# A change to a kernel

A Trainium2 kernel in raw Bass. Each change is traced through the code before it is run; then its result is given, and at the end why.

## The inputs

From the reference program:

~~~python
kernel_name = 'mk_adaln_d1_jaxref_r4_392f64'
~~~

The reference program's inputs, by name, type and shape:

~~~text
L0_attn_x: float32 [8, 512, 256]
L0_attn_gamma_h: float32 [256]
L0_attn_wq_h: float32 [256, 512]
L0_attn_wkv_h: float32 [256, 1024]
L0_attn_wo_h: float32 [512, 256]
L0_attn_ln_g: float32 [256]
L0_attn_ln_b: float32 [256]
L0_attn_wqkv_l: float32 [256, 1536]
L0_attn_wo_l: float32 [512, 256]
L0_attn_rt_q: float32 [256]
L0_attn_rt_kv: float32 [256]
L0_ffn_W_fc: float32 [1024, 256]
L0_ffn_W_proj: float32 [256, 1024]
L0_c: float32 [8, 256]
L0_wmod: float32 [256, 1536]
~~~

## The kernel

This version passes the check below. Parts that the changes do not touch are left out, as marked.

~~~python
from contextlib import ExitStack
import numpy as np
import concourse.bass as bass
from concourse import mybir
F32 = mybir.dt.float32
F32R = mybir.dt.float32r
BF16 = mybir.dt.bfloat16
I32 = mybir.dt.int32
ALU = mybir.AluOpType
ACT = mybir.ActivationFunctionType
AX = mybir.AxisListType
P = 128
B, N, D = 8, 512, 256
H, DH = 8, 64
INNER = H * DH
W = 64
SEL = 256
F = 4 * D
STEPS = 5
T = N // P
KD = D // P
PAIRS = H // 2
# ... lines 23 to 26 left out
LIGHT = PAIRS * T
HEAVY = PAIRS * (SEL // P)
SLOTS = LIGHT + HEAVY
# ... lines 30 to 32 left out
SLOT_UNITS = {
# ... lines 34 to 39 left out
    6: [("K", 3)],
    7: [("HV", 0), ("Z3", 0), ("Z3", 1)],
    8: [("FC", 0), ("FC", 1)],
    9: [("HQ", 0), ("FC", 2), ("YA", 0)],
    10: [("FC", 3), ("YA", 1), ("SR", 0)],
    11: [("FC", 4), ("YA", 2)],
    12: [("FC", 5), ("YA", 3), ("HK", 0)],
    13: [("RK", 0), ("FC", 6), ("YA", 4), ("SR", 1)],
    14: [("FC", 7), ("YA", 5)],
    15: [("YA", 6), ("ZT", 0)],
    16: [("YA", 7), ("ZT", 1), ("RK", 1)],
    17: [("HQ", 1), ("HK", 1)],
    18: [("LO", 0), ("NQ", 0)],
    19: [("LO", 1), ("NK", 0)],
    20: [("LO", 2), ("NV", 0)],
    21: [("LO", 3), ("NQ", 1)],
# ... lines 56 to 71 stand in the diff
    "setup": [("SC", 0), ("MB", 0), ("MC", 0)] + [("MR", i) for i in range(3)],
    "start": [("ZT", 0), ("ZT", 1), ("SR", 0), ("NQ", 0), ("NK", 0), ("RK", 0), ("NV", 0), ("SR", 1), ("NV", 1),
              ("NQ", 1), ("NV", 2), ("RK", 1), ("NK", 1)],
# ... lines 75 to 81 stand in the diff
}
BANKED = {s: [u for u in units if u[0] != "YA"] for s, units in SEGMENTS.items()}
# ... lines 84 to 104 left out
    bank, before = i % BANKS, i // BANKS
# ... lines 106 to 114 left out
        half, f = divmod(i, FT)
# ... lines 116 to 118 left out
    half, k = divmod(i, KD)
    tiles = half_tiles(half if segment == "tail" else None)
    return k, tiles, slice(tiles.start * P, tiles.stop * P)
def half_tiles(half):
    return range(T) if half is None else range(half * T // 2, (half + 1) * T // 2)
# ... lines 124 to 130 left out
def adaln_block_kernel(nc, x, gamma_h, wq_h, wkv_h, wo_h, ln_g, ln_b, wqkv_l, wo_l, rt_q, rt_kv,
                       w_fc, w_proj, c, wmod, out):
    with ExitStack() as ctx:
        def sb(name, shape, dt=F32):
            return ctx.enter_context(nc.sbuf_tensor(name, shape, dt))
        def sem(name):
            return ctx.enter_context(nc.semaphore(name))
# ... lines 138 to 157 left out
        h1 = sb("h1", [P, T, D])
        hn = sb("hn", [P, T, D])
        bn6 = sb("bn6", [P, 3, T, 6])
        mv = sb("mv", [P, 3, T, 2])
        veps = sb("veps", [P, 4, T])
        rstd = sb("rstd", [P, 4, T])
# ... lines 164 to 168 left out
        xT = [t[:, :, W:W + N] for t in xT_ring]
# ... lines 170 to 180 left out
        probs = sb("probs", [P, T + 1, 2 * SEL])
        probsT = sb("probsT", [P, 512])
        row_min = sb("row_min", [P, 3, 2])
        row_sum = sb("row_sum", [P, 3, 2])
        row_inv = sb("row_inv", [P, 3, 2])
# ... lines 186 to 193 left out
        gate_a = sb("gate_a", [P, D])
        gate_b = sb("gate_b", [P, D])
# ... lines 196 to 203 stand in the diff
        lg = hid[:, 0, :].rearrange("p (a d) -> p a d", a=2)
        hid_square = hid[:, 2, :]
# ... lines 206 to 212 left out
        raw_wfc = [x2[:, :, :], spikes[:, :, :].rearrange("p a n -> p (a n)").rearrange("p (t d) -> p t d", t=T)]
        raw_wproj = [membrane[:, :, :].rearrange("p a n -> p (a n)"), lx[:, :, :].rearrange("p a n -> p (a n)")]
        silu = hn[0:B, 0:3, :]
        siluT = sb("siluT", [P, KD, B])
        silu_first = h1[:, 0, :].rearrange("p (k n) -> p k n", k=KD)
        mod_norm, mod_gate, gates, gates_abs = (v[0:B, i, :] for i in range(4))
        gates_sign = probsT[0:B, :]
        ps_scores = ctx.enter_context(nc.psum_tensor("ps_scores", [P, 2, 512], F32))
# ... lines 221 to 248 left out
        min_ready = sem("min_ready")
        exp_ready = sem("exp_ready")
        inv_ready = sem("inv_ready")
        probs_ready = sem("probs_ready")
        pT_ready = sem("pT_ready")
        pT_copied = sem("pT_copied")
        oT_ready = sem("oT_ready")
        oT_copied = sem("oT_copied")
# ... lines 257 to 270 left out
        xT_high = sem("xT_high")
# ... lines 272 to 278 left out
        lx_loaded = sem("lx_loaded")
        gate_a_loaded = sem("gate_a_loaded")
        gate_b_loaded = sem("gate_b_loaded")
        lx_ready = sem("lx_ready")
# ... lines 283 to 285 left out
        x2_ready = sem("x2_ready")
        d_chain = sem("d_chain")
        z3_ready = sem("z3_ready")
        h2_high = sem("h2_high")
# ... lines 290 to 299 left out
        final_ready = sem("final_ready")
        waits_passed = sem("waits_passed")
        out_stored = sem("out_stored")
        def wait_drained(eng, segment, b, *units):
            last = {}
            for u in sorted(units, key=BANKED[segment].index):
                bank, before = bank_use(segment, b, u)
                last[bank] = before + 1
            for bank, count in last.items():
                eng.wait_ge(drained[bank], count)
        def mlp_weight(part, unit):
            kind, i = unit
            if kind == "WF":
                return wfcT[part][:, i // 2, (i % 2) * 512:(i % 2 + 1) * 512]
            return wprojT[part][:, 2 * i:2 * i + 2, :].rearrange("p a n -> p (a n)")
        def low_made_of(segment, b, i):
# ... lines 316 to 321 stand in the diff
            squared, square = (hid_squared, hid_square[:, cols]) if low is hid_low else \
                (tail_squared, hid_square[:, N // 2:N])
            if segment == "tail" and i % 2 == 0:
                square = hid_square[:, 0:N // 2]
            wait_drained(eng, segment, b, ("FC", i))
            if segment == "tail" and i == 1:
                eng.wait_ge(hid_low, FT * (B - 1))
            elif segment == "tail" or i > 0:
                eng.wait_ge(low, count - 1)
            eng.tensor_tensor(square, hid_relu[:, i % 2, cols], hid_relu[:, i % 2, cols],
                              ALU.mult).then_inc(squared, 1)
            eng.wait_ge(squared, count)
            eng.wait_ge(hid_high, FT * (b - 1) + i + 1)
            eng.tensor_tensor(hid_parts[1][:, i % 2, cols], square, hid_parts[0][:, i % 2, cols].bitcast(F32),
                              ALU.subtract).then_inc(low, 1)
        def final(eng, n, half):
            sp2 = spikes[:, half, :].rearrange("p (t d) -> p t d", t=2)
            eng.wait_ge(gate_b_loaded, 16 * n + 16)
            eng.wait_ge(y_free, 2 * n + half + 3)
# ... lines 341 to 347 stand in the diff
        @block.sync
        def _(sp):
# ... lines 350 to 379 left out
            def mod_row(n, first, last):
                row = mod_rows[n:n + 1, first * D:last * D] if isinstance(n, int) else \
                    mod_rows[bass.ds(n, 1), first * D:last * D]
# ... lines 383 to 386 left out
            def load_sorted(segment, n):
                sp.wait_ge(scattered, 128 * n + 128)
                seal_waits(sp)
                if segment != "start":
                    wait_drained(sp, segment, n - 1, ("HT", 1))
                for r in range(2):
                    sp.dma_start(routed[:, r, :, :], sorted_rows[r][N - SEL:N, :].rearrange(
                        "(t p) d -> p t d", p=P)).then_inc(sorted_loaded, 16)
            def store(n, half):
# ... lines 396 to 404 stand in the diff
            def iteration(segment, b, first=False, last=False):
                if not last:
                    sp.wait_ge(xT_high, 2 * b + 2)
# ... lines 408 to 411 left out
                if not first:
                    sp.wait_ge(final_ready, 2 * b - 1)
                    sp.dma_start(gate_b[:, :], mod_row(b - 1, 3, 4)).then_inc(gate_b_loaded, 16)
                    store_ho(segment, b)
                sp.dma_start(gate_a[:, :], mod_row(b, 2, 3)).then_inc(gate_a_loaded, 16)
                if not first:
                    sp.wait_ge(x2_ready, b)
                else:
                    wait_drained(sp, segment, b, ("WP", 3))
# ... lines 421 to 426 stand in the diff
            load_sorted("start", 0)
            iteration("first", 0, first=True)
            for b in range(1, B - 1):
                iteration("loop", b)
# ... lines 431 to 437 stand in the diff
        @block.gpsimd
        def _(pool):
# ... lines 440 to 444 left out
            pool.affine_select(out=ident[:, :], in_=ident[:, :], compare_op=ALU.not_equal, fill=1.0, base=0,
                               pattern=[[-1, P]], channel_multiplier=1).then_inc(consts_made, 1)
            pool.affine_select(out=later[:, :], in_=later[:, :], compare_op=ALU.is_gt, fill=0.0, base=0,
                               pattern=[[1, P]], channel_multiplier=-1).then_inc(consts_made, 1)
            pool.memset(veps[:, :, :], 1.0).then_inc(final_ready, 1)
            pool.memset(probs[:, T - 1:T + 1, :], 0.0).then_inc(zeros_made, 1)
            pool.wait_ge(consts_made, 6)
            pool.wait_ge(final_ready, 1)
            def rstd_of(i, chain, count, tiles=range(T)):
                ts = slice(tiles.start, tiles.stop)
                pool.tensor_scalar(veps[:, i, ts], mv[:, i, ts, 1], 1e-5, 1.0, ALU.add, ALU.mult).then_inc(chain, 1)
# ... lines 456 to 461 left out
            def rstd2(n):
# ... lines 463 to 465 left out
                pool.tensor_tensor(musq[:, :], mv[:, 1, :, 0], mv[:, 1, :, 0], ALU.mult).then_inc(pool_chain, 1)
                pool.wait_ge(pool_chain, 5 * n + 3)
                pool.tensor_tensor(musq[:, :], musq[:, :], mv[:, 1, :, 1], ALU.add).then_inc(pool_chain, 1)
# ... lines 469 to 472 left out
                pool.tensor_tensor(rstd[:, 3, :], veps[:, 3, :], neg_half[:, :], ALU.pow).then_inc(norm_ready, 1)
            def norm_rows(segment, n):
                pool.wait_ge(h1_ready, n + 1)
                if segment == "loop":
                    wait_drained(pool, segment, n - 1, ("Z3", 1))
# ... lines 478 to 482 left out
            def scatter(segment, n, r, t):
                if t == 0:
                    wait_drained(pool, segment, n - 1, ("RK", r))
# ... lines 486 to 497 left out
            def gather(n, last, in_tail=False):
                pool.wait_ge(rank_saved, n + 1)
# ... lines 500 to 505 stand in the diff
                    pool.indirect_dma_start(out=gathered[:, t, :], out_offset=None, in_=routed_out,
                                            in_offset=bass.IndirectOffsetOnAxis(ap=rank_kept[:, t:t + 1], axis=0)
                                            ).then_inc(there, 16)
            def rstd3(n, half=None):
# ... lines 510 to 512 left out
                rstd_of(2, pool_chain3, count, half_tiles(half)).then_inc(rstd3_ready, 1)
            def low_part(segment, b, k):
                wait_drained(pool, segment, b, ("ZT", k))
                pool.wait_ge(xT_high, 2 * b + k + 3)
                pool.tensor_tensor(xT_ring[1][:, k, 0:W], full[:, k, N - W:N], xT_ring[0][:, k, 0:W].bitcast(F32),
                                   ALU.subtract)
# ... lines 519 to 525 stand in the diff
                kind, i = u
                if kind == "FC":
                    if segment != "tail" or i % 2 == 0:
                        square_low(pool, segment, b, i)
                elif kind == "ZT":
                    low_part(segment, b, i)
                elif kind == "LO":
                    add_x(segment, b, i)
            def iteration(segment, b, first=False, last=False):
                for s in range(SLOTS):
                    for u in slot_units(s, first, last):
                        unit(segment, b, u)
# ... lines 538 to 546 stand in the diff
                    if not last:
                        if s == 2:
# ... lines 549 to 557 left out
                if not first:
# ... lines 559 to 568 left out
                    scatter("start", 0, r, t)
            iteration("first", 0, first=True)
# ... lines 571 to 581 stand in the diff
            act.dma_start(ln_cols[:, 0, :], ln_g.rearrange("(k p) -> p k", p=P), allow_slow_non_contiguous=True).then_inc(small_loaded, 16)
            act.dma_start(ln_cols[:, 1, :], ln_b.rearrange("(k p) -> p k", p=P), allow_slow_non_contiguous=True).then_inc(small_loaded, 16)
            act.dma_start(gamma_cols[:, 0, :], gamma_h.rearrange("(k p) -> p k", p=P), allow_slow_non_contiguous=True).then_inc(small_loaded, 16)
            act.wait_ge(c_loaded, 16)
            act.activation(silu[:, 1, :], silu[:, 0, :], ACT.Exp, scale=-1.0).then_inc(exp_c, 1)
# ... lines 587 to 589 left out
            def drain(segment, b, unit):
                bank, before = bank_use(segment, b, unit)
                act.wait_ge(filled[bank], before + 1)
                return ps_unit[bank], drained[bank]
            def query(segment, b, unit):
                kind, i = unit
                ps, free = drain(segment, b, unit)
                dst = qT_r[:, 2 * i:2 * i + 2, :] if kind == "HQ" else qT[:, i % 2, :]
                src = ps[:, :].rearrange("p (a n) -> p a n", a=2) if kind == "HQ" else ps[:, :]
                act.activation(dst, src, ACT.Copy, scale=-SCALE).then_inc(free, 1)
            def unit(segment, b, u):
# ... lines 601 to 610 left out
                elif kind == "ZT":
# ... lines 612 to 617 left out
                    act.activation(full[:, i, :], ps[:, :], ACT.Identity, bias=ln_cols[:, 1, i:i + 1],
                                   scale=ln_cols[:, 0, i:i + 1]).then_inc(free, 1)
                elif kind == "Z3":
                    ps, free = drain(segment, b, u)
                    n = b - 1
                    act.wait_ge(xT_low, 2 * B if segment == "tail" else 2 * b + 2)
# ... lines 624 to 628 left out
                    k, _, cols = norm_tokens(segment, i)
                    act.activation(full[:, k, cols], ps[:, cols], ACT.Identity, bias=shift_b[:, k, col],
                                   scale=scale_b[:, k, col]).then_inc(free, 1)
# ... lines 632 to 639 left out
                elif kind == "HT":
                    ps, _ = drain(segment, b, u)
                    for k in range(KD):
                        ins = act.activation(hT[0][:, i, k, :], ps[:, k * SEL:(k + 1) * SEL], ACT.Identity,
                                             scale=gamma_cols[:, 1, k:k + 1])
                    ins.then_inc(hT_high, 1)
                elif kind == "FC":
# ... lines 647 to 652 left out
                    _, cols = chunk_tokens(segment, i)
                    act.activation(hid_relu[:, i % 2, cols], ps[:, cols], ACT.Relu).then_inc(free, 1)
                    wait_drained(act, segment, b, u)
                    if i >= 2 or segment == "tail" or segment == "last":
                        act.wait_ge(hid_used, n - 1)
                    act.activation(hid_parts[0][:, i % 2, cols], hid_relu[:, i % 2, cols],
# ... lines 659 to 663 left out
            def exp_step(n, s):
                act.wait_ge(min_ready, n + 1)
                if isinstance(n, int) and n == 0:
                    act.wait_ge(zero_rows_stored, 16)
                    act.wait_ge(zeros_made, 2)
                lo, hi = score_columns(s)
                base = 0 if s < LIGHT else SEL
# ... lines 671 to 685 stand in the diff
                if not (isinstance(n, int) and n == 0):
                    act.wait_ge(oT_ready, n)
                act.activation(probsT[:, :], ps_pT[:, :], ACT.Copy).then_inc(pT_copied, 1)
            def iteration(segment, b, first=False, last=False):
                for s in range(SLOTS):
                    n = SLOTS * b + s
# ... lines 692 to 704 stand in the diff
            exp_step(1, 1)
            normalize(0, 0)
            iteration("first", 0, first=True)
# ... lines 708 to 714 stand in the diff
        def _(pe):
            def fill(segment, b, unit):
                bank, before = bank_use(segment, b, unit)
# ... lines 718 to 727 left out
            def unit(segment, b, u):
# ... lines 729 to 737 left out
                if kind in ("Q", "K", "NQ", "NK"):
                    if u == ("NQ", 0):
                        pe.wait_ge(xT_high, 2 * b + 4)
# ... lines 741 to 754 left out
                elif kind in ("HQ", "HK"):
                    r = 0 if kind == "HQ" else 1
                    if i == 0:
                        pe.wait_ge(hT_high, 2 * b + 1 + r)
                        if bank_use(segment, b, u)[0] != bank_use(segment, b, ("HT", r))[0]:
                            wait_drained(pe, segment, b, ("HT", r))
                    w = wq_r if kind == "HQ" else wkv_r
                    for j in range(2):
                        c0 = (2 * i + j) * P
                        ins = split_product(ps[:, j * SEL:(j + 1) * SEL], lambda p, k, cc: w[p][:, k, cc],
                                            slice(c0, c0 + P), lambda p, k, cc: hT[p][:, r, k, cc], slice(0, SEL))
                elif kind == "HV":
# ... lines 767 to 778 stand in the diff
                elif kind == "ZT":
                    pe.wait_ge(z_ready, b + 2)
                    for t in range(T):
                        ins = pe.transpose(ps[:, t * P:(t + 1) * P], xa[:, t, i * P:(i + 1) * P], ident[:, :])
                elif kind == "Z3":
                    k, tiles, _ = norm_tokens(segment, i)
                    pe.wait_ge(z3_ready, b + (i // KD if segment == "tail" else 0))
                    for t in tiles:
                        ins = pe.transpose(ps[:, t * P:(t + 1) * P], gathered[:, t, k * P:(k + 1) * P], ident[:, :])
                elif kind == "WF":
# ... lines 789 to 791 left out
                elif kind == "WP":
# ... lines 793 to 802 left out
                elif kind == "RK":
# ... lines 804 to 809 left out
                elif kind == "FC":
                    if i == 0:
                        pe.wait_ge(h2_high, 2 * b)
                        pe.wait_ge(h2_low, 2 * b)
                    if i == FT:
                        pe.wait_ge(h2_high, 2 * b + KD)
# ... lines 816 to 822 stand in the diff
                f, tokens = chunk_tokens(segment, i)
                if i == 0:
# ... lines 825 to 827 left out
                for t in range(tokens.start // P, tokens.stop // P):
                    for j, (hi, wi) in enumerate(((0, 0), (0, 1), (1, 0))):
                        ins = pe.matmul(ps_y[t // 2][:, (t % 2) * D:(t % 2 + 1) * D],
                                        hid_parts[hi][:, i % 2, t * P:(t + 1) * P], wprojT[wi][:, f, :],
# ... lines 832 to 834 left out
            def scores(segment, b, n, s):
                if isinstance(n, int) and n == 0:
                    pe.wait_ge(masks_made, 2)
                else:
                    pe.wait_ge(exp_ready, n)
                heads = [slice(h * DH, (h + 1) * DH) for h in range(2)]
                if s < LIGHT:
                    p, m = divmod(s, T)
                    if s == 0:
                        wait_drained(pe, segment, b, ("NQ", 0), ("NK", 0))
                    if m == 0 and p > 1:
                        wait_drained(pe, segment, b, ("Q", p), ("K", p))
                    for w, h in ((0, 0), (1, 1), (1, 0), (0, 1)):
                        lo = W if m == 0 or w == 1 else 0
                        hi = SEL - W if m == T - 1 or w == 0 else SEL
                        first_key, query = m * P - W + lo, m * P + w * W
                        ins = pe.matmul(ps_scores[w * W:(w + 1) * W, h, lo:hi],
                                        qT[heads[h], p % 2, query:query + W],
                                        kT[heads[h], p % 2, first_key:first_key + hi - lo], start=True, stop=True)
                else:
                    p, j = divmod(s - LIGHT, SEL // P)
                    if j == 0 and p % 2 == 0:
                        wait_drained(pe, segment, b, ("HQ", p // 2), ("HK", p // 2))
                    for h in range(2):
                        ins = pe.matmul(ps_scores[:, h, SEL:2 * SEL], qT_r[heads[h], p, j * P:(j + 1) * P],
                                        kT_r[heads[h], p, :], start=True, stop=True)
                ins.then_inc(scores_ready, 1)
            def turn(n, s):
                pe.wait_ge(probs_ready, n + 1)
                if not (isinstance(n, int) and n == 0):
                    pe.wait_ge(pT_copied, n)
                for t in range(2):
                    for h in range(2):
                        ins = pe.transpose(ps_pT[:, (2 * t + h) * P:(2 * t + h + 1) * P],
                                           probs[:, probs_buffer(s), h * SEL + t * P:h * SEL + (t + 1) * P],
                                           ident[:, :])
                ins.then_inc(pT_ready, 1)
            def attend(segment, b, n, s):
                pe.wait_ge(pT_copied, n + 1)
                if not (isinstance(n, int) and n == 0):
                    pe.wait_ge(oT_copied, n)
                if s < LIGHT:
                    p, m = divmod(s, T)
                    values = [v[:, (m + t) % T, :] for t in range(2)]
                    if p == 0 and m == 2:
                        wait_drained(pe, segment, b, ("V", 3))
                else:
                    p, _ = divmod(s - LIGHT, SEL // P)
                    values = [v_r[:, t, :] for t in range(2)]
                    if s == LIGHT:
                        wait_drained(pe, segment, b, ("HV", 0), ("HV", 1))
                for t in range(2):
                    for h in range(2):
                        c0 = p * P + h * DH
                        ins = pe.matmul(ps_oT[h * DH:(h + 1) * DH, 0:P], values[t][:, c0:c0 + DH],
                                        probsT[:, (2 * t + h) * P:(2 * t + h + 1) * P],
                                        start=(t == 0), stop=(t == 1))
                ins.then_inc(oT_ready, 1)
            def iteration(segment, b, first=False, last=False):
# ... lines 894 to 905 stand in the diff
            pe.wait_ge(silu_ready, 1)
            ps, full_bank = fill("setup", 0, ("SC", 0))
# ... lines 908 to 929 left out
            for u in SEGMENTS["start"]:
                if u == ("NQ", 0):
                    pe.wait_ge(low_made, KD)
                    pe.wait_ge(wo_loaded, 32)
                unit("start", -1, u)
            scores("start", -1, 0, 0)
            scores("start", -1, 1, 1)
            wait_drained(pe, "start", -1, *PROJECTED_AHEAD)
            iteration("first", 0, first=True)
# ... lines 939 to 947 stand in the diff
                bank, before = bank_use(segment, b, unit)
                dve.wait_ge(filled[bank], before + 1)
                return ps_unit[bank], drained[bank]
            def stats1(n):
                dve.wait_ge(x_loaded, 16 * n + 16)
                for t in range(T):
                    ins = dve.bn_stats(bn6[:, 0, t, :], xa[:, t, :])
# ... lines 955 to 957 left out
                for t in range(T):
                    ins = dve.bn_aggr(mv[:, 0, t, :], bn6[:, 0, t, :])
# ... lines 960 to 1003 left out
            def compare(segment, n, r, tiles=range(T)):
                if tiles.start == 0:
                    wait_drained(dve, segment, n - 1, ("SR", r))
                    if r == 1:
                        wait_drained(dve, segment, n - 1, ("RK", 0))
# ... lines 1009 to 1017 left out
                if tiles.stop == T:
# ... lines 1019 to 1025 stand in the diff
                    dve.tensor_copy(xT_ring[0][:, k, 0:W], full[:, k, N - W:N])
                dve.tensor_copy(parts[0][:, k, cols], full[:, k, cols]).then_inc(highs, 1)
                if kind == "Z3":
                    dve.wait_ge(highs, KD * n + i + 1)
# ... lines 1030 to 1050 stand in the diff
                for t in half_tiles(half):
                    ins = dve.bn_aggr(mv[:, 2, t, :], bn6[:, 2, t, :])
                ins.then_inc(mv3_ready, 1)
            def third_norm(n, half=None):
                count = n + 1 + (half or 0)
# ... lines 1056 to 1062 stand in the diff
                n = b - 1
                done = 2 * (STEPS - 1) * n + (STEPS - 1) * half
                yh = ps_y[half][:, :]
                spk = spikes[:, half, :]
                if step == 1:
# ... lines 1068 to 1071 left out
                dve.wait_ge(lif_chain, done + step - 1)
                dve.scalar_tensor_tensor(out=spk, in0=yh, scalar=THRESHOLDS[step - 1], in1=spk, op0=ALU.is_gt,
                                         op1=ALU.add).then_inc(y_free if step == STEPS else lif_chain, 1)
            def minimum(n, s):
# ... lines 1076 to 1086 stand in the diff
                dve.tensor_copy(dst[:, p, m * P:(m + 1) * P], ps_oT[:, 0:P]).then_inc(oT_copied, 1)
            def unit(segment, b, u):
                kind, i = u
                if kind in ("WF", "WP"):
                    ps, free = drain(segment, b, u)
                    dve.wait_ge(high_made, WF_HIGH + FIRST_WEIGHTS.index(u) + 1)
                    dve.tensor_tensor(mlp_weight(1, u), ps[:, :], mlp_weight(0, u).bitcast(F32),
                                      ALU.subtract).then_inc(free, 1)
                elif kind in ("V", "NV", "HV"):
                    if segment == "start":
                        dve.wait_ge(mod_stored, 32)
                    ps, free = drain(segment, b, u)
                    dve.tensor_copy(v_r[:, i, :] if kind == "HV" else v[:, i, :], ps[:, :]).then_inc(free, 1)
                elif kind == "HT":
                    ps, free = drain(segment, b, u)
                    dve.wait_ge(hT_high, 2 * b + i + 1)
                    for k in range(KD):
                        ins = dve.scalar_tensor_tensor(
                            out=hT[1][:, i, k, :], in0=ps[:, k * SEL:(k + 1) * SEL], scalar=gamma_cols[:, 1, k:k + 1],
                            in1=hT[0][:, i, k, :].bitcast(F32), op0=ALU.mult, op1=ALU.subtract)
                    ins.then_inc(free, 1)
                elif kind == "RK":
                    ps, free = drain(segment, b, u)
                    if segment != "start":
                        dve.wait_ge(rank_saved, b + 1)
# ... lines 1112 to 1123 stand in the diff
            def routed_weights(k):
                dve.wait_ge(high_made, KD + 1 + 2 * k)
                dve.tensor_tensor(wq_r[1][:, k, :], raw_wq[:, k, :], wq_r[0][:, k, :].bitcast(F32),
                                  ALU.subtract).then_inc(low_made, 1)
                dve.wait_ge(high_made, KD + 2 + 2 * k)
                dve.tensor_tensor(wkv_r[1][:, k, :], raw_wkv[k], wkv_r[0][:, k, :].bitcast(F32),
# ... lines 1130 to 1143 stand in the diff
                        stats1(b + 1)
                    if s == 3:
# ... lines 1146 to 1158 left out
            def iteration(segment, b, first=False, last=False):
                for s in range(SLOTS):
                    n = SLOTS * b + s
# ... lines 1162 to 1172 stand in the diff
                        unit(segment, b, u)
                    stages(segment, b, s, first, last)
            step = [0]
            def link(ins):
                step[0] += 1
                ins.then_inc(setup_chain, 1)
                dve.wait_ge(setup_chain, step[0])
            dve.memset(ps_scores[0:W, :, SEL - W:SEL], MASKED).then_inc(masks_made, 1)
            dve.memset(ps_scores[W:P, :, 0:W], MASKED).then_inc(masks_made, 1)
            dve.wait_ge(exp_c, 1)
            link(dve.tensor_scalar(silu[:, 1, :], silu[:, 1, :], 1.0, None, ALU.add))
            link(dve.reciprocal(silu[:, 1, :], silu[:, 1, :]))
# ... lines 1185 to 1194 left out
            dve.tensor_scalar(mod_a[:, 0, :], ps[:, D:2 * D], 1.0, None, ALU.add).then_inc(free, 1)
# ... lines 1196 to 1200 left out
            cols = ps[:, 0:4 * B].rearrange("p (q b) -> p q b", q=4)
            dve.tensor_copy(shift_b[:, :, :], cols[:, 0:KD, :])
            dve.tensor_scalar(scale_b[:, :, :], cols[:, KD:2 * KD, :], 1.0, None, ALU.add).then_inc(free, 1)
# ... lines 1204 to 1211 left out
            dve.tensor_scalar(mod_norm[:, 0:D], ps[0:B, D:2 * D], 1.0, None, ALU.add).then_inc(free, 1)
# ... lines 1213 to 1229 left out
            unit("start", -1, ("RK", 0))
            unit("start", -1, ("NV", 0))
            unit("start", -1, ("NV", 1))
            compare("start", 0, 1)
            unit("start", -1, ("NV", 2))
            unit("start", -1, ("RK", 1))
            minimum(0, 0)
            minimum(1, 1)
            invert(0, 0)
            iteration("first", 0, first=True)
# ... lines 1240 to 1259 stand in the diff
                square_low(dve, "tail", B, FT + 2 * s - 1)
                neuron(B, 0, s)
# ... lines 1262 to 1264 left out
            dve.wait_ge(final_ready, 2 * B)
# ... lines 1266 to 1283 left out
~~~

## The check

Each version is built for the chip and then run in the instruction-level simulator with its race detector on. The run must end, and the outputs must be finite and agree with the reference within bounds. A version can fail by a data race, a semaphore race, a deadlock, NaN or inf, wrong values, a read of memory that it has not written, or a refusal by the build. The simulator fills memory that was never written with NaN and refuses most reads of bytes that still belong to an earlier tile.

## Change 1, to the kernel above

~~~diff
--- before.py
+++ after.py
@@ -56,16 +56,42 @@
     22: [("NV", 1), ("NK", 1)],
     23: [("NV", 2)],
 }
+LAST_ORDER = [*range(LIGHT // 2), *range(LIGHT, SLOTS), *range(LIGHT // 2, LIGHT)]
+LAST_UNITS = {
+    0: [("HT", 0), ("V", 3)],
+    1: [("HT", 1), ("HO", 0), ("HO", 1)],
+    2: [("HQ", 0)],
+    3: [("HK", 0)],
+    4: [("HV", 1)],
+    5: [("HV", 0), ("HQ", 1)],
+    6: [("HK", 1)],
+    8: [("Z3", 0), ("Z3", 1), ("FC", 0)],
+    9: [("FC", 1), ("Q", 2)],
+    10: [("FC", 2), ("YA", 0), ("K", 2)],
+    11: [("FC", 3), ("YA", 1)],
+    12: [("FC", 4), ("YA", 2)],
+    13: [("Q", 3), ("YA", 3)],
+    14: [("FC", 5), ("K", 3)],
+    15: [("FC", 6), ("YA", 4)],
+    16: [("YA", 5)],
+    17: [("FC", 7)],
+    18: [("HX", 0), ("HX", 1)],
+    19: [("YA", 6)],
+    20: [("YA", 7)],
+    23: [("LO", 0)],
+}
 FIRST_UNITS = {8: [("WF", 0), ("WF", 1)], 9: [("WF", 2)], 10: [("WF", 3), ("WP", 0)], 11: [("WP", 1)],
                12: [("WP", 2)], 13: [("WP", 3)]}
 FIRST_WEIGHTS = [u for units in FIRST_UNITS.values() for u in units]
 MLP_UNITS = ("HO", "Z3", "FC", "YA")
-NEXT_UNITS = ("ZT", "SR", "RK", "NQ", "NK", "NV")
 PROJECTED_AHEAD = [("NQ", 1), ("NK", 1), ("NV", 0), ("NV", 1), ("NV", 2)]
 def slot_units(slot, first, last):
-    units = [u for u in SLOT_UNITS[slot]
-             if not (first and u[0] in MLP_UNITS) and not (last and u[0] in NEXT_UNITS)]
+    if last:
+        return LAST_UNITS.get(slot, [])
+    units = [u for u in SLOT_UNITS[slot] if not (first and u[0] in MLP_UNITS)]
     return units + FIRST_UNITS.get(slot, []) if first else units
+def slot_at(position, last):
+    return LAST_ORDER[position] if last and 0 <= position < SLOTS else position % SLOTS
 def iteration_units(first, last):
     return [u for s in range(SLOTS) for u in slot_units(s, first, last)]
 SEGMENTS = {
@@ -75,7 +101,7 @@
     "first": iteration_units(True, False),
     "loop": iteration_units(False, False),
     "last": iteration_units(False, True),
-    "tail": [("HO", 0), ("HO", 1), ("Z3", 0), ("Z3", 1), ("FC", 0), ("FC", 1), ("FC", 2), ("YA", 0),
+    "tail": [("LO", 1), ("LO", 2), ("LO", 3), ("Z3", 0), ("Z3", 1), ("FC", 0), ("FC", 1), ("FC", 2), ("YA", 0),
              ("Z3", 2), ("Z3", 3)]
             + [u for i in range(3, 2 * FT) for u in (("FC", i), ("YA", i - 2))]
             + [("YA", 2 * FT - 2), ("YA", 2 * FT - 1)],
@@ -196,8 +222,9 @@
         lx = sb("lx", [P, T, D])
         gathered = hn
         x2 = sb("x2", [P, T, D])
-        h2T = xT
+        x2_last = h1
         hT = [sb(f"hT{i}", [P, 2, KD, SEL], F32R) for i in range(2)]
+        hT_whole = [t[:, :, :, :].rearrange("p r k n -> p (r k n)").rearrange("p (k n) -> p k n", k=KD) for t in hT]
         hid = sb("hid", [P, 3, N])
         hid_parts = [sb(f"hid_parts{i}", [P, 2, N], F32R) for i in range(2)]
         hid_relu = hid[:, 0:2, :]
@@ -316,6 +343,10 @@
             if segment != "tail":
                 return hid_low, FT * (b - 1) + i + 1
             return (tail_low, i // 2 + 1) if i % 2 else (hid_low, FT * (B - 1) + i // 2 + 1)
+        def h2T(segment):
+            return hT_whole if segment == "last" else xT
+        def x2_rows(n):
+            return x2_last if n == B - 1 else x2
         def square_low(eng, segment, b, i):
             _, cols = chunk_tokens(segment, i)
             low, count = low_made_of(segment, b, i)
@@ -341,7 +372,7 @@
             eng.tensor_tensor(sp2, sp2, gate_b[:, :].unsqueeze(1).to_broadcast([P, 2, D]),
                               ALU.mult).then_inc(out_chain, 1)
             eng.wait_ge(out_chain, 2 * n + half + 1)
-            eng.tensor_tensor(sp2, sp2, x2[:, 2 * half:2 * half + 2, :], ALU.add).then_inc(final_ready, 1)
+            eng.tensor_tensor(sp2, sp2, x2_rows(n)[:, 2 * half:2 * half + 2, :], ALU.add).then_inc(final_ready, 1)
         def seal_waits(eng):
             eng.sem_inc(waits_passed, 1)
         block = ctx.enter_context(nc.Block())
@@ -396,9 +427,9 @@
                 sp.wait_ge(final_ready, 2 * n + half + 2)
                 sp.dma_start(batch(out, n)[:, 2 * half:2 * half + 2, :],
                              spikes[:, half, :].rearrange("p (t d) -> p t d", t=2)).then_inc(out_stored, 16)
-            def store_ho(segment, b):
+            def store_ho(segment, b, kind="HO"):
                 for t in range(2):
-                    wait_drained(sp, segment, b, ("HO", t))
+                    wait_drained(sp, segment, b, (kind, t))
                     seal_waits(sp)
                 sp.dma_start(routed_out[N - SEL:N, :].rearrange("(t p) d -> p t d", p=P),
                              ho).then_inc(ho_stored, 16)
@@ -421,6 +452,8 @@
                 sp.dma_start(lx[:, :, :], batch(x, b)).then_inc(lx_loaded, 16)
                 if not last:
                     load_sorted(segment, b + 1)
+                if last:
+                    store_ho(segment, b, "HX")
                 if not first:
                     store(b - 1, 0)
                     store(b - 1, 1)
@@ -431,7 +464,6 @@
             iteration("last", B - 1, last=True)
             sp.wait_ge(final_ready, 2 * B - 1)
             sp.dma_start(gate_b[:, :], mod_row(B - 1, 3, 4)).then_inc(gate_b_loaded, 16)
-            store_ho("tail", B)
             store(B - 1, 0)
             store(B - 1, 1)
             sp.wait_ge(out_stored, 32 * B + 16)
@@ -500,6 +532,8 @@
                 pool.wait_ge(ho_stored, 16 * n + 16)
                 if not last:
                     pool.wait_ge(scattered, 128 * n + 256)
+                if in_tail:
+                    wait_drained(pool, "last", n, ("Z3", 0), ("Z3", 1))
                 seal_waits(pool)
                 for t in range(T):
                     there = tail_gathered if in_tail and t >= T // 2 else rows_gathered
@@ -519,7 +553,8 @@
                 pool.tensor_tensor(xT[1][:, k, :], full[:, k, :], xT[0][:, k, :].bitcast(F32),
                                    ALU.subtract).then_inc(xT_low, 1)
             def add_x(segment, b, t):
-                pool.wait_ge(lx_loaded, 16 * b + 16)
+                n = B - 1 if segment == "tail" else b
+                pool.wait_ge(lx_loaded, 16 * n + 16)
                 wait_drained(pool, segment, b, ("LO", t))
                 pool.tensor_tensor(lx[:, t, :], lx[:, t, :], lg[:, t % 2, :], ALU.add).then_inc(lx_ready, 1)
             def unit(segment, b, u):
@@ -538,9 +573,11 @@
                     if not first:
                         if s == 3:
                             gather(b - 1, last)
-                        if s == 5:
+                        if s == (6 if last else 5):
                             rstd3(b - 1)
-                        if s == 20:
+                        if last and s == 20:
+                            gather(b, True, in_tail=True)
+                        if s == (22 if last else 20):
                             final(pool, b - 1, 0)
                     if s == 3:
                         save_rank(b)
@@ -571,11 +608,14 @@
             for b in range(1, B - 1):
                 iteration("loop", b)
             iteration("last", B - 1, last=True)
-            gather(B - 1, True, in_tail=True)
             for half in range(2):
+                for t in half_tiles(half):
+                    if t > 0:
+                        add_x("tail", B, t)
                 rstd3(B - 1, half)
             for u in SEGMENTS["tail"]:
-                unit("tail", B, u)
+                if u[0] != "LO":
+                    unit("tail", B, u)
             final(pool, B - 1, 0)
         @block.scalar
         def _(act):
@@ -671,15 +711,15 @@
                 for h in range(2):
                     ins = act.activation(probs[:, probs_buffer(s), h * SEL + lo:h * SEL + hi],
                                          ps_scores[:, h, base + lo:base + hi], ACT.Exp,
-                                         bias=row_min[:, s % 3, h:h + 1], scale=-1.0,
-                                         accum_out=row_sum[:, s % 3, h:h + 1])
+                                         bias=row_min[:, n % 3, h:h + 1], scale=-1.0,
+                                         accum_out=row_sum[:, n % 3, h:h + 1])
                 ins.then_inc(exp_ready, 1)
             def normalize(n, s):
                 act.wait_ge(inv_ready, n + 1)
                 lo, hi = score_columns(s)
                 for h in range(2):
                     part = probs[:, probs_buffer(s), h * SEL + lo:h * SEL + hi]
-                    ins = act.activation(part, part, ACT.Identity, scale=row_inv[:, s % 3, h:h + 1])
+                    ins = act.activation(part, part, ACT.Identity, scale=row_inv[:, n % 3, h:h + 1])
                 ins.then_inc(probs_ready, 1)
             def copy_pT(n, s):
                 act.wait_ge(pT_ready, n + 1)
@@ -692,13 +732,13 @@
                     if first and s in (1, 2):
                         routed_weights(s - 1)
                     if not (first and s == 0):
-                        copy_pT(n - 1, (s - 1) % SLOTS)
+                        copy_pT(n - 1, slot_at(s - 1, last))
                     if not (last and s + 2 >= SLOTS):
-                        exp_step(n + 2, (s + 2) % SLOTS)
+                        exp_step(n + 2, slot_at(s + 2, last))
                     for u in slot_units(s, first, last):
                         unit(segment, b, u)
                     if not (last and s + 1 >= SLOTS):
-                        normalize(n + 1, (s + 1) % SLOTS)
+                        normalize(n + 1, slot_at(s + 1, last))
             for u in SEGMENTS["start"]:
                 unit("start", -1, u)
             exp_step(0, 0)
@@ -708,7 +748,7 @@
             for b in range(1, B - 1):
                 iteration("loop", b)
             iteration("last", B - 1, last=True)
-            copy_pT(SLOTS * B - 1, SLOTS - 1)
+            copy_pT(SLOTS * B - 1, LIGHT - 1)
             for u in SEGMENTS["tail"]:
                 unit("tail", B, u)
         @block.tensor
@@ -767,12 +807,15 @@
                     ins = split_product(ps[:, :], lambda p, k, cc: hT[p][:, 1, k, cc], slice(i * P, i * P + P),
                                         lambda p, k, cc: wkv_r[p][:, k, cc], slice(INNER, 2 * INNER))
                 elif kind == "LO":
-                    pe.wait_ge(oT_copied, SLOTS * b + LIGHT)
+                    if segment == "loop" or segment == "first":
+                        pe.wait_ge(oT_copied, SLOTS * b + LIGHT)
+                    else:
+                        pe.wait_ge(oT_copied, SLOTS * (B - 1) + LAST_ORDER.index(LIGHT - T + i) + 1)
                     for p in range(PAIRS):
                         ins = pe.matmul(ps[:, 0:D], loT[:, p, i * P:(i + 1) * P], wo_light[:, p, :],
                                         start=(p == 0), stop=(p == PAIRS - 1))
-                elif kind == "HO":
-                    pe.wait_ge(oT_copied, SLOTS * b)
+                elif kind in ("HO", "HX"):
+                    pe.wait_ge(oT_copied, SLOTS * b if kind == "HO" else SLOTS * b + LAST_ORDER.index(SLOTS - 1) + 1)
                     for p in range(PAIRS):
                         ins = pe.matmul(ps[:, 0:D], hoT[:, p, i * P:(i + 1) * P], wo_heavy[:, p, :],
                                         start=(p == 0), stop=(p == PAIRS - 1))
@@ -816,7 +859,7 @@
                         pe.wait_ge(h2_low, 2 * b + KD)
                     f, cols = chunk_tokens(segment, i)
                     ins = split_product(ps[:, cols], lambda p, k, cc: wfcT[p][:, k, cc], slice(f * P, f * P + P),
-                                        lambda p, k, cc: h2T[p][:, k, cc], cols)
+                                        lambda p, k, cc: h2T(segment)[p][:, k, cc], cols)
                 ins.then_inc(full_bank, 1)
             def project(segment, b, i):
                 n = FT * (b - 1) + i
@@ -894,12 +937,12 @@
                 for s in range(SLOTS):
                     n = SLOTS * b + s
                     if not (last and s + 2 >= SLOTS):
-                        scores(segment, b, n + 2, (s + 2) % SLOTS)
+                        scores(segment, b, n + 2, slot_at(s + 2, last))
                     for u in slot_units(s, first, last):
                         unit(segment, b, u)
                     turn(n, s)
                     if not (first and s == 0):
-                        attend(segment, b, n - 1, (s - 1) % SLOTS)
+                        attend(segment, b, n - 1, slot_at(s - 1, last))
                 if not last:
                     wait_drained(pe, segment, b, *PROJECTED_AHEAD)
             pe.wait_ge(consts_made, 6)
@@ -939,9 +982,11 @@
             for b in range(1, B - 1):
                 iteration("loop", b)
             iteration("last", B - 1, last=True)
-            attend("tail", B, SLOTS * B - 1, SLOTS - 1)
+            unit("tail", B, ("LO", 1))
+            attend("tail", B, SLOTS * B - 1, LIGHT - 1)
             for u in SEGMENTS["tail"]:
-                unit("tail", B, u)
+                if u != ("LO", 1):
+                    unit("tail", B, u)
         @block.vector
         def _(dve):
             def drain(segment, b, unit):
@@ -1019,7 +1064,7 @@
                     ins.then_inc(compared, 1)
             def high_part(segment, b, unit):
                 kind, i = unit
-                n, highs, parts = (b + 1, xT_high, xT) if kind == "ZT" else (b - 1, h2_high, h2T)
+                n, highs, parts = (b + 1, xT_high, xT) if kind == "ZT" else (b - 1, h2_high, h2T(segment))
                 k, _, cols = norm_tokens(segment, i)
                 wait_drained(dve, segment, b, unit)
                 if kind == "ZT":
@@ -1030,21 +1075,22 @@
                     dve.tensor_tensor(parts[1][:, k, cols], full[:, k, cols], parts[0][:, k, cols].bitcast(F32),
                                       ALU.subtract).then_inc(h2_low, 1)
             def add_rows(n, half=None):
-                dve.wait_ge(lx_ready, T * n + T)
+                dve.wait_ge(lx_ready, T * n + (T if half is None else half_tiles(half).stop))
                 if half is None:
                     dve.wait_ge(rows_gathered, 64 * n + 64)
                 elif half == 0:
                     dve.wait_ge(rows_gathered, 64 * n + 32)
                 else:
                     dve.wait_ge(tail_gathered, 32)
-                dve.wait_ge(final_ready, 2 * n + 1)
+                if half is None:
+                    dve.wait_ge(final_ready, 2 * n + 1)
                 ts = slice(half_tiles(half).start, half_tiles(half).stop)
-                dve.tensor_tensor(x2[:, ts, :], lx[:, ts, :], gathered[:, ts, :], ALU.add).then_inc(x2_ready, 1)
+                dve.tensor_tensor(x2_rows(n)[:, ts, :], lx[:, ts, :], gathered[:, ts, :], ALU.add).then_inc(x2_ready, 1)
             def stats3(n, half=None):
                 count = n + 1 + (half or 0)
                 dve.wait_ge(x2_ready, count)
                 for t in half_tiles(half):
-                    ins = dve.bn_stats(bn6[:, 2, t, :], x2[:, t, :])
+                    ins = dve.bn_stats(bn6[:, 2, t, :], x2_rows(n)[:, t, :])
                 ins.then_inc(d_chain, 1)
                 dve.wait_ge(d_chain, count)
                 seal_waits(dve)
@@ -1056,7 +1102,7 @@
                 dve.wait_ge(mv3_ready, count)
                 dve.wait_ge(rstd3_ready, count)
                 for t in half_tiles(half):
-                    ins = dve.tensor_scalar(gathered[:, t, :], x2[:, t, :], mv[:, 2, t, 0:1], rstd[:, 2, t:t + 1],
+                    ins = dve.tensor_scalar(gathered[:, t, :], x2_rows(n)[:, t, :], mv[:, 2, t, 0:1], rstd[:, 2, t:t + 1],
                                             ALU.subtract, ALU.mult)
                 ins.then_inc(z3_ready, 1)
             def neuron(b, half, step, chunks=FT):
@@ -1076,11 +1122,11 @@
                 dve.wait_ge(scores_ready, n + 1)
                 lo, hi = score_columns(s)
                 base = 0 if s < LIGHT else SEL
-                dve.tensor_reduce(row_min[:, s % 3, :], ps_scores[:, :, base + lo:base + hi], AX.X,
+                dve.tensor_reduce(row_min[:, n % 3, :], ps_scores[:, :, base + lo:base + hi], AX.X,
                                   ALU.min).then_inc(min_ready, 1)
             def invert(n, s):
                 dve.wait_ge(exp_ready, n + 1)
-                dve.reciprocal(row_inv[:, s % 3, :], row_sum[:, s % 3, :]).then_inc(inv_ready, 1)
+                dve.reciprocal(row_inv[:, n % 3, :], row_sum[:, n % 3, :]).then_inc(inv_ready, 1)
             def copy_out(n, s):
                 dve.wait_ge(oT_ready, n + 1)
                 dst, (p, m) = (loT, divmod(s, T)) if s < LIGHT else (hoT, divmod(s - LIGHT, SEL // P))
@@ -1112,12 +1158,15 @@
                     dve.tensor_copy(rank[:, i, :], ps[:, 0:T]).then_inc(free, 1)
                 elif kind == "LO":
                     ps, free = drain(segment, b, u)
-                    dve.wait_ge(gate_a_loaded, 16 * b + 16)
+                    n = B - 1 if segment == "tail" else b
+                    dve.wait_ge(gate_a_loaded, 16 * n + 16)
                     if i >= 2:
-                        dve.wait_ge(lx_ready, T * b + i - 1)
+                        dve.wait_ge(lx_ready, T * n + i - 1)
                     dve.tensor_tensor(lg[:, i % 2, :], ps[:, 0:D], gate_a[:, :], ALU.mult).then_inc(free, 1)
-                elif kind == "HO":
+                elif kind in ("HO", "HX"):
                     ps, free = drain(segment, b, u)
+                    if kind == "HX":
+                        dve.wait_ge(gate_a_loaded, 16 * b + 16)
                     dve.tensor_tensor(ho[:, i, :], ps[:, 0:D], gate_a[:, :], ALU.mult).then_inc(free, 1)
                 elif kind in ("ZT", "Z3"):
                     high_part(segment, b, u)
@@ -1130,14 +1179,16 @@
                                   ALU.subtract).then_inc(low_made, 1)
             NEURON = {17: [(0, 1), (0, 2)], 18: [(0, 3), (0, 4), (0, 5)], 19: [(1, 1), (1, 2)],
                       20: [(1, 3), (1, 4), (1, 5)]}
+            LAST_NEURON = {21: [(0, 1), (0, 2), (0, 3)], 22: [(0, 4), (0, 5), (1, 1), (1, 2)],
+                           23: [(1, 3), (1, 4), (1, 5)]}
             def stages(segment, b, s, first, last):
                 if not first:
-                    if s == 5:
+                    if s == (6 if last else 5):
                         add_rows(b - 1)
                         stats3(b - 1)
-                    if s == 6:
+                    if s == (7 if last else 6):
                         third_norm(b - 1)
-                    for half, step in NEURON.get(s, []):
+                    for half, step in (LAST_NEURON if last else NEURON).get(s, []):
                         neuron(b, half, step)
                 if not last:
                     if s == 1:
@@ -1162,11 +1213,11 @@
                     if first and s in (2, 3):
                         routed_weights(s - 2)
                     if not (first and s < 2):
-                        copy_out(n - 2, (s - 2) % SLOTS)
+                        copy_out(n - 2, slot_at(s - 2, last))
                     if not (last and s + 1 >= SLOTS):
-                        invert(n + 1, (s + 1) % SLOTS)
+                        invert(n + 1, slot_at(s + 1, last))
                     if not (last and s + 2 >= SLOTS):
-                        minimum(n + 2, (s + 2) % SLOTS)
+                        minimum(n + 2, slot_at(s + 2, last))
                     if not last and s == 7:
                         stats2(b + 1)
                     for u in slot_units(s, first, last):
@@ -1240,20 +1291,22 @@
             for b in range(1, B - 1):
                 iteration("loop", b)
             iteration("last", B - 1, last=True)
-            copy_out(SLOTS * B - 2, SLOTS - 2)
-            copy_out(SLOTS * B - 1, SLOTS - 1)
-            for t in range(2):
-                unit("tail", B, ("HO", t))
-            for half in range(2):
-                add_rows(B - 1, half)
-                stats3(B - 1, half)
-            for half in range(2):
-                third_norm(B - 1, half)
+            copy_out(SLOTS * B - 2, LIGHT - 2)
+            unit("tail", B, ("LO", 1))
+            copy_out(SLOTS * B - 1, LIGHT - 1)
+            add_rows(B - 1, 0)
+            stats3(B - 1, 0)
+            unit("tail", B, ("LO", 2))
+            unit("tail", B, ("LO", 3))
+            third_norm(B - 1, 0)
+            add_rows(B - 1, 1)
+            stats3(B - 1, 1)
             for i in range(KD):
                 high_part("tail", B, ("Z3", i))
             for i in range(1, FT, 2):
                 square_low(dve, "tail", B, i)
                 if i == 1:
+                    third_norm(B - 1, 1)
                     for j in range(KD, 2 * KD):
                         high_part("tail", B, ("Z3", j))
             for s in range(1, STEPS):
~~~

### Trace

1. The diff in order.
 - `LAST_ORDER`, `LAST_UNITS` and `slot_at` reorder the last iteration.
 - The tail segment gains `LO` 1 to 3 and drops `HO`.
 - `x2_last = h1` and `hT_whole` alias old buffers, chosen by `h2T(segment)` and `x2_rows(n)`.
 - SP: `HX` rows are stored inside the last iteration, and the tail store goes.
 - Pool: the tail gather moves to position 20 with a wait on `Z3`. `rstd3` moves to 6 and `final` to 22. `add_x` runs in the tail.
 - ACT: `row_min`, `row_sum` and `row_inv` are indexed by `n % 3`, and calls go through `slot_at`.
 - PE: `scores` and `attend` go through `slot_at`. The `LO` and `HX` waits use `LAST_ORDER`.
 - DVE: `minimum`, `invert` and `copy_out` go through `slot_at`. The `add_rows` waits change, `LAST_NEURON` is added, and the tail is reordered.

2. Numbers: T = 4, PAIRS = 4, LIGHT = 16, HEAVY = 4*2 = 8, SLOTS = 24. `LAST_ORDER` is 0..7, 16..23, 8..15. Position 8 is slot 16, position 15 is slot 23, position 16 is slot 8, position 23 is slot 15. `slot_at(24, last)` is never needed, since `s + 2 >= SLOTS` guards it. `slot_at(-1, True)` gives 23 and `slot_at(-2, True)` gives 22, which are the slots that ended iteration B-2. The boundary is right.

3. Statistics rows. Could `n % 3` differ between writer and reader? `minimum`, `exp_step`, `invert` and `normalize` all index by the same n. In older iterations 24*b is a multiple of 3, so the index equals `s % 3`. Three rows still separate n, n+1 and n+2.

4. `hT_whole` as h2. `HV` 0 and `HQ` 1 are at position 5 and `HK` 1 at 6. `Z3` is at 8. DVE writes `hT_whole` in `high_part` after `wait_drained` of `Z3`. The Trainium skill says matmuls complete in program order, so the filled transposes imply that the earlier reads of hT are over. The view is P x 2 x 512, the same bytes. In the tail `h2T` returns `xT`, last read by `K` 3 at position 14. That closes.

5. `x2_last = h1`. `norm_rows` and the second norm run only for a next batch, so h1 has no later printed user. The removed `final_ready` wait guarded x2 against `final(B-2)`. The tail now writes h1 and `final(B-2)` reads x2, so the wait is not needed there.

6. `LO` counts. Row i needs slots 12+i. `LAST_ORDER.index(12)` is 20, so the wait is for 24*(B-1)+21, and copy n = 24*(B-1)+20 is made at DVE position 22. PE meets `LO` 0 at 23. For `LO` 1 the wait is +22, which is `copy_out` for position 21, at DVE position 23. `LO` 2 needs +23, which `copy_out(SLOTS * B - 2, ...)` gives, and `LO` 3 needs +24. `HX` needs index(23)+1 = 16, and it is placed at 18. No cycle shows.

7. The tail `lg` ring. `LO` 2 on DVE waits for `lx_ready` 4n+1 and `LO` 3 for 4n+2. Pool gives 4n+2 before `rstd3(B-1, 0)` and 4n+4 after it. DVE issues `stats3(B-1, 0)` before `LO` 2 and 3 and waits for rstd only in `third_norm`. ACT's tail `FC` 0 overwrites hid row 0, where lg lives. It depends on `high_part`, which follows `add_rows(B-1, 1)` and its wait for 4n+4. Both the order and the deadlock question close.

8. Gather at position 20. `ho_stored` for n = B-1 comes from `store_ho(segment, b, "HX")`, after both `HX` units at 18. `gathered` is also read by PE's `Z3`, covered by `wait_drained(pool, "last", n, ("Z3", 0), ("Z3", 1))`. Gate_a for `HX` has its own wait.

9. The probs path. `exp_step(n + 2, slot_at(s + 2, last))` and `normalize(n + 1, slot_at(s + 1, last))` write `probs[:, probs_buffer(slot), ...]`. Does PE read the same buffer? Its loop body still has `turn(n, s)`, with s the position, and `turn` reads `probs[:, probs_buffer(s), ...]`. Positions 0 to 7 agree. From position 8 writer and reader pass different slots: 16 against 8, 17 against 9, and so on.

10. Could `probs_buffer` map both slots alike? Its body is left out, but the printed code constrains it. `scores` leaves out the first W columns for light m = 0 and the last W for m = 3, and `attend` multiplies all 256 columns by values that wrap with `(m + t) % T`. So those two tiles need buffers with standing zeros. Buffers 3 and 4 are zeroed in the printed lines: `pool.memset(probs[:, T - 1:T + 1, :], 0.0)`. Heavy slots fill all 256 columns per head, which would erase zeros set only once, so heavy slots stay out of the buffers of those two tiles. Slot 8 (m = 0) and slot 16 so use different buffers. At position 8 `turn` therefore transposes an old light tile. The values of slots 8 to 23 are damaged in the last batch.

11. Is the misdirected read also unordered? At position 9 `turn(n, 9)` waits only for `probs_ready` n+1, which is `normalize` of position 9, and for the earlier `pT_copied`. ACT in its position 9 runs `copy_pT(n - 1)`, then `exp_step` for position 11 (slot 19) and `normalize` for position 10 (slot 18). `exp_step` needs `scores_ready`, and PE issues that score before `turn` at 9. Nothing holds either write until `turn` at 9 ends; `copy_pT(n - 1)` covers only the previous turn. So slots 17, 18 and 19 need distinct buffers, and they fill the three that keep no edge zeros. The same holds at each later heavy triple, so the heavy ring has period 3.

12. Light m = 1 sits outside the buffers that keep edge zeros, since it fills all 256 columns too. If it is fixed per m, position 9 is harmless only if it equals the buffer of slot 17, and position 13 only if it equals that of slot 21, which is slot 18's buffer by period 3. Both cannot hold. If it is `s % 3`, position 9 reads buffer 0, which `normalize` of slot 18 is rewriting in place. Either way PE reads an SBUF tile while ScalarE writes it, with no semaphore between.

13. Forecast. The layout, `LO`, `HX` and tail changes close. The fault is the unconverted `turn(n, s)` in the last iteration. Its wrong values appear only at the comparison, while the race detector meets the unordered ScalarE write against the TensorE transpose during the run. The exact buffer numbers are in lines left out, so wrong values remain the second candidate.

Verdict before the run: it fails with a data race (chance of passing: 3 in 100).

### Result

The version failed with a data race.

~~~text
RaceCondition: Single-core race (core 0)
WRITE(probs) without proper synchronization with prior op READ(probs) which is PE instruction #4713, but this WRITE is only synchronized with PE instructions through #4700.
Prior Instruction I-10432 :  PE Matmult wait:S[pT_copied]>=177 out=[dt.float32@ps_pT_set:[[512, 128], [1, 128]]] in=[dt.float32@ident_set:[[128, 128], [1, 128]], dt.float32@probs_set+512:[[2560, 128], [1, 128]]] start_tensor_calc=True stop_tensor_calc=True is_transpose=True tile_size=(128, 128) tile_position=(0, 0) 
Current Instruction I-3853 : ACT Activation wait:S[min_ready]>=180 out=[dt.float32@probs_set+512:[[2560, 128], [1, 256]], dt.float32@row_sum_set+4:[[6, 128], [1, 1]]] in=[dt.float32@ps_scores_set+256:[[1024, 128], [1, 256]], dt.float32@row_min_set+4:[[6, 128], [1, 1]], -1, 0] func=ActivationFunctionType.Exp 
~~~

## Trying a fix

Steps 9 and 11 found this. The write waits for `min_ready` 180, so n = 179: position 11, slot 19. The read waits for `pT_copied` 177: position 9, `turn` passed 9 instead of 17. Both use `probs` +512, buffer 1. `turn` needs `slot_at(s, last)`.

~~~diff
--- before.py
+++ after.py
@@ -941,5 +941,5 @@
                     for u in slot_units(s, first, last):
                         unit(segment, b, u)
-                    turn(n, s)
+                    turn(n, slot_at(s, last))
                     if not (first and s == 0):
                         attend(segment, b, n - 1, slot_at(s - 1, last))
~~~

With the slot mapped, each transpose reads the buffer its own softmax filled. `exp_step` for n + 2 follows `copy_pT(n - 1)`, so three neighbouring tiles need distinct buffers. Heavy slots likely rotate by three, and the seams 6, 7, 16, 17 and 22, 23, 8, 9 likely match the old heavy seams. No count changes. The remaining risk is a second fault in the tail banks or left-out waits that this race hid. Chance of passing: 80 in 100.

The patched version passed the check.

The pass confirms that mapping the slot in `turn` removes the race and gives outputs within bounds, in the simulator; the patched version was not run on a chip. It cures the fault: PE now transposes the tile that ScalarE filled. No wait is added, no part of the change is given up, and the printed calls show no other place to mend. The rotation by three and the seams named before this run rest on the left-out `probs_buffer`: step 11 inferred the rotation from the waits, and the match of the seams was a guess.

## Why change 1 failed

The rule is that a buffer which another engine reads may be rewritten only where a wait orders the write after that engine's last read of it. It rests on the Trainium skill's overview, by which engines run in parallel and synchronize only through semaphores. Before the change writer and reader used the same `s`, so `copy_pT` covered that read. A chip would be harmed too, since PE transposes the wrong tile whatever the timing.

The trace in hindsight. Steps 9 and 11 decided it, and their account of the calls and waits holds. The body of `probs_buffer` is left out, so steps 10 to 12 inferred the layout from the zero memset and the wait distances. The message settles part of it: position 9 reads buffer 1, so step 12's branch "If it is `s % 3`, position 9 reads buffer 0" is not the case that holds. Step 10's "The values of slots 8 to 23 are damaged in the last batch" goes further than the printed lines: at some positions the two slots may share a buffer. The patched version leaves the places closed in steps 3 to 8 as they were, and it passed in the simulator. That settles nothing about a chip.

To carry over. When a change makes slot number differ from loop position, list every call on every engine that takes the slot, and check that the writer and the reader of each ring buffer receive the same one. A call that the diff leaves unchanged, such as `turn(n, s)`, deserves the same check as the edited ones.
